# A change to a kernel

A Trainium2 kernel in Tile for eight cores. Each change is traced through the code before it is run; then its result is given, and at the end why.

## The inputs

From the reference program:

~~~python
kernel_name = 'mk_conv_attn_hybrid_d2_conv_nchw512_r2_44bffa'
~~~

The reference program's inputs, by name, type and shape, before any split over the cores:

~~~text
x: bfloat16 [4, 256, 32, 32]
L0_conv_wq: bfloat16 [32, 256]
L0_conv_wk: bfloat16 [32, 256]
L0_conv_wv: bfloat16 [256, 256]
L0_conv_gamma: bfloat16 [1]
L1_attn_gn_scale: bfloat16 [256]
L1_attn_gn_bias: bfloat16 [256]
L1_attn_w_qkv: bfloat16 [256, 768]
L1_attn_b_qkv: bfloat16 [768]
L1_attn_w_proj: bfloat16 [256, 256]
L1_attn_b_proj: bfloat16 [256]
L1_ffn_Wr: bfloat16 [256, 8]
L1_ffn_br: bfloat16 [8]
L1_ffn_W1: bfloat16 [8, 256, 1024]
L1_ffn_b1: bfloat16 [8, 1024]
L1_ffn_W2: bfloat16 [8, 1024, 256]
L1_ffn_b2: bfloat16 [8, 256]
~~~

## The kernel

This version passes the check below. Parts that the changes do not touch are left out, as marked.

~~~python
import numpy as np
from contextlib import ExitStack
from concourse import mybir, bass
from concourse.libnrt import PhysicalAddress, get_dma_mask_from_physical, logical_to_physical_core_id
from concourse.kernels.custom_comms.operand import DstId, remote_transfer
F32 = mybir.dt.float32
BF = mybir.dt.bfloat16
I32 = mybir.dt.int32
I16 = mybir.dt.int16
A = mybir.ActivationFunctionType
ALU = mybir.AluOpType
AX = mybir.AxisListType
PSUM = bass.MemoryType.PSUM
ET = mybir.EngineType
NG = 2
TG = 256
CAP = 64
NS = 8 * CAP
SAFE = 80.0
def input_shard_spec():
    return {"x": (("core_a", "core_b"), None, None, None)}
def bc(ap, axis, n):
    u = ap.unsqueeze(axis)
    shp = list(u.shape)
    shp[axis] = n
    return u.to_broadcast(shp)
def phys_of(arm, logical):
    return logical_to_physical_core_id(logical, arm.node_id_4, trn_type="TRN2")
def send(arm, dst_phys, remote_sem, src, dst, one=False):
    pa = PhysicalAddress.from_phys(dst_phys)
    mask = get_dma_mask_from_physical(arm.pa.phys, dst_phys)
    return remote_transfer(
        dst_ids=[DstId(rid=pa.rid, pnc=pa.pnc)],
        dma_engine_mask=mask & -mask if one else mask,
        remote_sem=remote_sem.sem, src=src, dst=dst)
def n_engines(src_phys, dst_phys):
    return bin(get_dma_mask_from_physical(src_phys, dst_phys)).count("1")
def kernel(tc, ins, outs):
    nc = tc.nc
    ins = {k: v[tuple(slice(None) for _ in v.shape)] for k, v in ins.items()}
    pid = nc.sync.partition_id()
    half = pid % 2
    GROUP = [list(range(8))]
    with ExitStack() as es:
        cp = es.enter_context(tc.tile_pool(name="const", bufs=1))
        wk = es.enter_context(tc.tile_pool(name="work", bufs=2))
        pp = es.enter_context(tc.tile_pool(name="pbuf", bufs=4))
        l0cm = tc.tile_pool(name="l0", bufs=1)
        lp = l0cm.__enter__()
        psS = es.enter_context(tc.tile_pool(name="psS", bufs=2, space=PSUM))
        psA = es.enter_context(tc.tile_pool(name="psA", bufs=2, space=PSUM))
        psG = es.enter_context(tc.tile_pool(name="psG", bufs=2, space=PSUM))
        es.enter_context(tc.manual_schedule(engines={ET.PE, ET.Activation, ET.DVE, ET.SP}))
        def S():
            return psS.tile([128, 2, 512], F32, name="S", tag="S")
        def ACC():
            return psA.tile([128, 512], F32, name="acc", tag="acc")
        def GEN(shape, dt=F32):
            return psG.tile(shape, dt, name="gen", tag="gen")
        mm = nc.tensor.matmul
        nc.scalar.preload_act_table_set("natural_log_exp_and_others")
        wqk_sb = cp.tile([64, 256], BF, name="wqk_sb")
        nc.scalar.dma_start(out=wqk_sb[0:32], in_=ins["L0_conv_wq"])
        nc.scalar.dma_start(out=wqk_sb[32:64], in_=ins["L0_conv_wk"])
        x_sb = lp.tile([128, 2, 1024], BF, name="x_sb")
# ... lines 66 to 68 left out
        wv_sb = cp.tile([128, 2, 256], BF, name="wv_sb")
        nc.scalar.dma_start(out=wv_sb[:], in_=ins["L0_conv_wv"].rearrange("(t p) c -> p t c", p=128))
        gam = cp.tile([128, 1], BF, name="gam")
        nc.scalar.dma_start(out=gam[:], in_=ins["L0_conv_gamma"].unsqueeze(0).to_broadcast([128, 1]))
        wqkv_sb = lp.tile([128, 2, 768], BF, name="wqkv_sb")
        nc.sync.dma_start(out=wqkv_sb[:], in_=ins["L1_attn_w_qkv"].rearrange("(t p) c -> p t c", p=128))
        gns = cp.tile([128, 2], BF, name="gns")
        gnb = cp.tile([128, 2], BF, name="gnb")
        nc.sync.dma_start(out=gns[:], in_=ins["L1_attn_gn_scale"].rearrange("(t p) -> p t", p=128))
        nc.sync.dma_start(out=gnb[:], in_=ins["L1_attn_gn_bias"].rearrange("(t p) -> p t", p=128))
        bq_sb = cp.tile([1, 768], BF, name="bq_sb")
        nc.sync.dma_start(out=bq_sb[:], in_=ins["L1_attn_b_qkv"].unsqueeze(0))
        wp_sb = cp.tile([128, 2, 256], BF, name="wp_sb")
        nc.sync.dma_start(out=wp_sb[:], in_=ins["L1_attn_w_proj"].rearrange("(t p) c -> p t c", p=128))
        bp_sb = cp.tile([1, 256], BF, name="bp_sb")
        nc.sync.dma_start(out=bp_sb[:], in_=ins["L1_attn_b_proj"].unsqueeze(0))
        br_sb = cp.tile([1, 8], BF, name="br_sb")
        nc.sync.dma_start(out=br_sb[:], in_=ins["L1_ffn_br"].unsqueeze(0))
        wr_sb = cp.tile([128, 2, 8], BF, name="wr_sb")
        nc.sync.dma_start(out=wr_sb[:], in_=ins["L1_ffn_Wr"].rearrange("(t p) c -> p t c", p=128))
        b1_sb = cp.tile([8, 1024], BF, name="b1_sb")
        nc.sync.dma_start(out=b1_sb[:], in_=ins["L1_ffn_b1"])
        b2_sb = cp.tile([8, 256], BF, name="b2_sb")
        nc.sync.dma_start(out=b2_sb[:], in_=ins["L1_ffn_b2"])
        W1 = [cp.tile([128, 2, 1024], BF, name=f"w1_{e}") for e in range(8)]
        W2 = [cp.tile([128, 8, 256], BF, name=f"w2_{e}") for e in range(8)]
        def load_w1(e):
            nc.sync.dma_start(out=W1[e][:], in_=ins["L1_ffn_W1"][e].rearrange("(t p) h -> p t h", p=128))
        def load_w2(e):
            nc.sync.dma_start(out=W2[e][:], in_=ins["L1_ffn_W2"][e].rearrange("(t p) c -> p t c", p=128))
        for e in range(7):
            load_w1(e)
        jmp = cp.tile([128, 128], F32, name="jmp")
        nc.gpsimd.iota(jmp[:], pattern=[[1, 128]], base=0, channel_multiplier=-1, allow_small_or_imprecise_dtypes=True)
        warm = cp.tile([128, 512], BF, name="warm")
        nc.vector.memset(warm[:], 0.0)
        onesb = cp.tile([128, 128], BF, name="onesb")
        nc.vector.memset(onesb[:], 1.0)
        quart = cp.tile([128, 1], BF, name="quart")
        nc.vector.memset(quart[:], 0.25)
        eps5 = cp.tile([128, 1], F32, name="eps5")
        nc.vector.memset(eps5[:], 1e-5)
        identb = cp.tile([128, 128], BF, name="identb")
        nc.vector.tensor_scalar(identb[:], jmp[:], 0.0, None, op0=ALU.is_equal)
        identf = cp.tile([128, 128], F32, name="identf")
        nc.vector.tensor_scalar(identf[:], jmp[:], 0.0, None, op0=ALU.is_equal)
        onesf = cp.tile([128, 128], F32, name="onesf")
        nc.vector.memset(onesf[:], 1.0)
        v0 = lp.tile([128, 8, 257], BF, name="v0")
        nc.gpsimd.memset(v0[:, :, 256:257], 1.0)
        mhalf = cp.tile([128, 2], F32, name="mhalf")
        nc.gpsimd.memset(mhalf[:], -0.5)
        jg = cp.tile([128, 16, 8], I32, name="jg")
        nc.gpsimd.iota(jg[:], pattern=[[8, 16], [0, 8]], base=0, channel_multiplier=-1)
        jgf = cp.tile([128, 128], F32, name="jgf")
        nc.gpsimd.tensor_copy(jgf[:], jg[:].rearrange("p a b -> p (a b)"))
        U = cp.tile([128, 128], BF, name="U")
        nc.gpsimd.tensor_scalar(U[:], jmp[:], 0.0, None, op0=ALU.is_gt)
        wr3 = lp.tile([128, 2, 3, 256], BF, name="wr3")
        for k in range(2):
            nc.gpsimd.tensor_copy(wr3[:, k].rearrange("p t (h d) -> p t h d", h=8), wqkv_sb[:, k].rearrange("p (h t d) -> p t h d", h=8, t=3))
        bq3 = cp.tile([1, 3, 256], BF, name="bq3")
        nc.gpsimd.tensor_copy(bq3[:].rearrange("p t (h d) -> p t h d", h=8), bq_sb[:].rearrange("p (h t d) -> p t h d", h=8, t=3))
        iot = cp.tile([128, NS], I16, name="iot")
        nc.gpsimd.iota(iot[:], pattern=[[1, NS]], base=1, channel_multiplier=0)
        eid = cp.tile([128, 8], F32, name="eid")
        nc.gpsimd.iota(eid[:], pattern=[[1, 8]], base=0, channel_multiplier=0, allow_small_or_imprecise_dtypes=True)
        eoff4 = cp.tile([1, 2, 2, 8], BF, name="eoff4")
        nc.gpsimd.memset(eoff4[:], 0.0)
        nc.gpsimd.iota(eoff4[:, 1], pattern=[[0, 2], [CAP, 8]], base=0, channel_multiplier=0, allow_small_or_imprecise_dtypes=True)
        one4 = cp.tile([1, 2, 2, 8], BF, name="one4")
        nc.gpsimd.memset(one4[:], 0.0)
        nc.gpsimd.memset(one4[:, 1], 1.0)
        Ee = cp.tile([8, 8, CAP], F32, name="Ee")
        nc.gpsimd.iota(Ee[:], pattern=[[1, 8], [0, CAP]], base=0, channel_multiplier=-1, allow_small_or_imprecise_dtypes=True)
        E = cp.tile([8, NS], BF, name="E")
        nc.gpsimd.tensor_scalar(E[:], Ee[:].rearrange("p a b -> p (a b)"), 0.0, None, op0=ALU.is_equal)
        v1 = cp.tile([128, 8, 8, 33], BF, name="v1")
        nc.gpsimd.memset(v1[:, :, :, 32:33], 1.0)
        pw = S()
        def dummy(n, i=0, w=512):
            for _ in range(n):
                mm(pw[:, i, 0:w], warm[:, 0:128], warm[:, 0:w], start=True, stop=True, skip_group_check=True)
        dummy(4)
        pt = GEN([128, 2, 64], BF)
        for k in range(2):
            nc.tensor.transpose(pt[:, k], wqk_sb[:, k * 128:(k + 1) * 128], identb[0:64, 0:64])
        wqT = cp.tile([128, 2, 4, 32], BF, name="wqT")
        wkT = cp.tile([128, 2, 4, 32], BF, name="wkT")
        nc.vector.tensor_copy(wkT[:], bc(pt[:, :, 32:64], 2, 4))
        nc.vector.tensor_copy(wqT[:], bc(pt[:, :, 0:32], 2, 4))
        pt2 = GEN([128, 2, 256], BF)
        for k in range(2):
            for o in range(2):
                nc.tensor.transpose(pt2[:, k, o * 128:(o + 1) * 128], wv_sb[:, o, k * 128:(k + 1) * 128], identb[:])
        wvT = cp.tile([128, 2, 256], BF, name="wvT")
        nc.scalar.copy(wvT[:], pt2[:])
        dummy(1)
        qT0 = lp.tile([128, 1024], BF, name="qT0")
        kT0 = lp.tile([128, 512], BF, name="kT0")
        sa = S()
        for k in range(2):
            mm(sa[:, 0], wkT[:, k].rearrange("p a b -> p (a b)"), x_sb[:, k, 0:512], start=(k == 0), stop=(k == 1))
        for k in range(2):
            mm(sa[:, 1], wqT[:, k].rearrange("p a b -> p (a b)"), x_sb[:, k, 0:512], start=(k == 0), stop=(k == 1))
        nc.vector.tensor_copy(kT0[:], sa[:, 0])
        nc.scalar.copy(qT0[:, 0:512], sa[:, 1])
        gq0 = ACC()
        for k in range(2):
            mm(gq0[:], wqT[:, k].rearrange("p a b -> p (a b)"), x_sb[:, k, 512:1024], start=(k == 0), stop=(k == 1))
        nc.scalar.copy(qT0[:, 512:1024], gq0[:])
        gamf = cp.tile([128, 1], F32, name="gamf")
        nc.gpsimd.tensor_copy(gamf[:], gam[:])
        def l0_scores(ip):
            s = S()
            for r in range(2):
                ib = 2 * ip + r
                rg = 32 * (ib % 4)
                mm(s[:, r], qT0[rg:rg + 32, ib * 128:(ib + 1) * 128], kT0[rg:rg + 32, :], start=True, stop=True)
            return s
        def l0_v(ip, eng):
            g = GEN([128, 2, 256])
            for r in range(2):
                ib = 2 * ip + r
                for k in range(2):
                    mm(g[:, r], x_sb[:, k, ib * 128:(ib + 1) * 128], wvT[:, k], start=(k == 0), stop=(k == 1))
            if eng is nc.scalar:
                nc.scalar.activation(v0[:, 2 * ip:2 * ip + 2, 0:256], g[:], A.Copy, scale=gamf[:])
            else:
                nc.vector.tensor_scalar(v0[:, 2 * ip:2 * ip + 2, 0:256], g[:], gamf[:], None, op0=ALU.mult)
        sqq = lp.tile([128, 1024], BF, name="sqq")
        sqk = lp.tile([128, 512], BF, name="sqk")
# ... lines 201 to 210 left out
        nmx = wk.tile([128, 2], F32, name="nmx")
# ... lines 212 to 216 left out
        nm1 = wk.tile([2, 1], F32, name="nm1")
# ... lines 218 to 221 left out
        sh = wk.tile([128, 1], F32, name="sh")
        nc.vector.tensor_scalar(sh[:], pn3[:, 0:1], -0.5, SAFE, op0=ALU.mult, op1=ALU.add)
        shift0 = cp.tile([128, 1], F32, name="shift0")
# ... lines 225 to 227 left out
        xT = lp.tile([128, 4, 256], BF, name="xT")
# ... lines 229 to 233 left out
        g1 = cp.tile([128, 128], F32, name="g1")
        nc.vector.tensor_scalar(g1[:], jgf[:], 0.0, 1.0 / 8192, op0=ALU.is_le, op1=ALU.mult)
        Gm = cp.tile([128, 128], F32, name="Gm")
        nc.vector.scalar_tensor_tensor(Gm[:], jgf[:], -8.0, g1[:], op0=ALU.is_gt, op1=ALU.mult)
        gnsf = cp.tile([128, 2], F32, name="gnsf")
        nc.vector.tensor_copy(gnsf[:], gns[:])
        os_ = [ACC(), ACC(), GEN([128, 512]), GEN([128, 512])]
        for ip in range(4):
            P = pp.tile([128, 2, 512], BF, name="P", tag="P")
# ... lines 243 to 249 left out
        t0 = lp.tile([128, 4, 256], F32, name="t0")
        t1b = lp.tile([128, 4, 256], BF, name="t1b")
        sqt = lp.tile([128, 4, 256], BF, name="sqt")
        base = cp.tile([128, 4, 256], F32, name="base")
        sm = lp.tile([128, 4], F32, name="sm")
        ss = lp.tile([128, 4], F32, name="ss")
        den = lp.tile([128, 4], F32, name="den")
        deni = lp.tile([128, 4], F32, name="deni")
        junk = lp.tile([128, 256], BF, name="junk")
        pw = S()
        for jb in range(4):
            nc.vector.tensor_scalar(den[:, jb:jb + 1], os_[jb][:, 256:257], 1e-30, None, op0=ALU.max)
            nc.vector.reciprocal(deni[:, jb:jb + 1], den[:, jb:jb + 1])
            nc.vector.scalar_tensor_tensor(t0[:, jb], os_[jb][:, 0:256], deni[:, jb:jb + 1], xT[:, jb], op0=ALU.mult, op1=ALU.add, accum_out=sm[:, jb:jb + 1])
            nc.scalar.activation(junk[:], t0[:, jb], A.Square, accum_out=ss[:, jb:jb + 1])
        mean = lp.tile([128, 4], F32, name="mean")
        nc.vector.tensor_scalar(mean[:], sm[:], 1.0 / 256, None, op0=ALU.mult)
        msq = lp.tile([128, 4], F32, name="msq")
        nc.vector.tensor_tensor(msq[:], mean[:], mean[:], op=ALU.mult)
        var = lp.tile([128, 4], F32, name="var")
        nc.vector.scalar_tensor_tensor(var[:], ss[:], 1.0 / 256, msq[:], op0=ALU.mult, op1=ALU.subtract)
        dummy(6)
        rl = lp.tile([128, 4], F32, name="rl")
        nc.scalar.activation(rl[:], var[:], A.Ln, bias=eps5[:])
        rs = lp.tile([128, 4], F32, name="rs")
        nc.scalar.activation(rs[:], rl[:], A.Exp, scale=-0.5)
        nm2 = lp.tile([128, 4], F32, name="nm2")
        nc.vector.scalar_tensor_tensor(nm2[:], mean[:], -1.0, rs[:], op0=ALU.mult, op1=ALU.mult)
        r1 = lp.tile([128, 4], F32, name="r1")
        nc.gpsimd.tensor_scalar(r1[:], rs[:], 1.0, 1.0, op0=ALU.mult, op1=ALU.add)
        for i in range(2):
            nc.vector.tensor_scalar(t1b[:, i], t0[:, i], mean[:, i:i + 1], rs[:, i:i + 1], op0=ALU.subtract, op1=ALU.mult)
            nc.scalar.activation(t1b[:, 2 + i], t0[:, 2 + i], A.Identity, scale=rs[:, 2 + i:3 + i], bias=nm2[:, 2 + i:3 + i])
        for i in range(2):
            nc.vector.tensor_tensor(sqt[:, i], t1b[:, i], t1b[:, i], op=ALU.mult)
            nc.scalar.activation(sqt[:, 2 + i], t1b[:, 2 + i], A.Square)
        hTo = cp.tile([128, 1024], BF, name="hTo")
        hTp = cp.tile([128, 1024], BF, name="hTp")
        sto = cp.tile([128, 4], F32, name="sto")
        stp = cp.tile([128, 4], F32, name="stp")
        pst = ACC()
        gT_ = [GEN([128, 512], BF), GEN([128, 512], BF)]
        order = (0, 2, 1, 3)
        for jb in order:
# ... lines 294 to 305 left out
        with tc.collective(replica_groups=GROUP, shared_outs=[hTp[:], stp[:]], sems=2) as cc:
            for arm in tc.SwitchCoreId([ET.Pool], n=512):
                peer = phys_of(arm, arm.logical ^ 1)
                cc.remote_dma_fused([send(arm, peer, cc.sems[0], sto[:], stp[:], one=True)])
                cc.remote_dma_fused([send(arm, peer, cc.sems[1], hTo[:], hTp[:])])
            cc.wait_inc(cc.sems[0], 1, acquire=[stp[:]])
            got = cc.wait_inc(cc.sems[1], 16, acquire=[hTp[:]])
        for jb in range(4):
            nc.gpsimd.tensor_scalar(base[:, jb], t0[:, jb], r1[:, jb:jb + 1], nm2[:, jb:jb + 1], op0=ALU.mult, op1=ALU.add)
        wrf = cp.tile([128, 2, 8], F32, name="wrf")
        nc.vector.tensor_copy(wrf[:], wr_sb[:])
        pm = GEN([128, 32])
        for k in range(2):
            mm(pm[:, 0:8], onesf[:], wrf[:, k], start=(k == 0), stop=(k == 1), skip_group_check=True)
        mm(pm[:, 8:16], onesb[0:1, :], br_sb[:], start=True, stop=True, skip_group_check=True)
        cm = cp.tile([128, 8], F32, name="cm")
        nc.vector.tensor_scalar(cm[:], pm[:, 0:8], 1.0 / 256, None, op0=ALU.mult)
        brb = cp.tile([128, 8], F32, name="brb")
        nc.vector.tensor_copy(brb[:], pm[:, 8:16])
        wrc = cp.tile([128, 2, 8], F32, name="wrc")
        nc.vector.tensor_tensor(wrc[:], wrf[:], bc(cm[:], 1, 2), op=ALU.subtract)
        gw = GEN([128, 2, 256], BF)
        for k in range(2):
            for c in range(2):
                nc.tensor.transpose(gw[:, c, k * 128:(k + 1) * 128], wp_sb[:, k, c * 128:(c + 1) * 128], identb[:])
        wpTf = lp.tile([128, 2, 256], F32, name="wpTf")
        nc.vector.tensor_copy(wpTf[:], gw[:])
        gb = GEN([128, 8, 8], BF)
        for hb in range(8):
            nc.tensor.transpose(gb[:, hb], b1_sb[:, hb * 128:(hb + 1) * 128], identb[0:8, 0:8])
        b1T = cp.tile([128, 8, 8], BF, name="b1T")
        nc.vector.tensor_copy(b1T[:], gb[:])
        dummy(4)
        gg = ACC()
        ggv = gg[:, 0:4].rearrange("p (k i) -> p k i", k=2)
        mm(gg[:, 0:4], Gm[:], sto[:], start=True, stop=False)
        mm(gg[:, 0:4], Gm[:], stp[:], start=False, stop=True)
        gmu = cp.tile([128, 2, 2], F32, name="gmu")
        nc.vector.tensor_copy(gmu[:], ggv)
        gb_ = cp.tile([128, 2], F32, name="gb_")
        nc.vector.scalar_tensor_tensor(gb_[:], gmu[:, :, 0], -1.0, gmu[:, :, 0], op0=ALU.mult, op1=ALU.mult)
        gvar = cp.tile([128, 2], F32, name="gvar")
        nc.vector.tensor_tensor(gvar[:], gb_[:], gmu[:, :, 1], op=ALU.add)
        gl_ = cp.tile([128, 2], F32, name="gl_")
        nc.scalar.activation(gl_[:], gvar[:], A.Ln, bias=eps5[:])
        grs = cp.tile([128, 2], F32, name="grs")
        nc.scalar.activation(grs[:], gl_[:], A.Exp, scale=-0.5)
        dummy(4)
        W3 = cp.tile([128, 2, 3, 256], BF, name="W3")
        for k in range(2):
            nc.vector.tensor_scalar(W3[:, k, 0:2], wr3[:, k, 0:2], gnsf[:, k:k + 1], grs[:, k:k + 1], op0=ALU.mult, op1=ALU.mult)
        Aa = cp.tile([128, 2], F32, name="Aa")
        nc.vector.tensor_tensor(Aa[:], gnsf[:], grs[:], op=ALU.mult)
        mA = cp.tile([128, 2], F32, name="mA")
        nc.vector.tensor_tensor(mA[:], gmu[:, :, 0], Aa[:], op=ALU.mult)
        Bb = cp.tile([128, 2], BF, name="Bb")
# ... lines 362 to 364 left out
        qT = [cp.tile([128, 512], BF, name=f"qT{g}") for g in range(2)]
        kT = [cp.tile([128, 1024], BF, name=f"kT{g}") for g in range(2)]
        bqk = cp.tile([128, 4], F32, name="bqk")
        vbc = cp.tile([128, 2], BF, name="vbc")
        hTs = (hTo, hTp)
        def hview(ch, k, lo, n):
            return hTs[ch][:, k * 512 + lo:k * 512 + lo + n]
        def biases():
            pb = GEN([128, 6])
            for t in range(3):
                for g in range(2):
                    c = 2 * t + g
                    for k in range(2):
                        mm(pb[:, c:c + 1], wr3[:, k, t, g * 128:(g + 1) * 128], Bb[:, k:k + 1], start=(k == 0), stop=False, skip_group_check=True)
                    mm(pb[:, c:c + 1], bq3[0:1, t, g * 128:(g + 1) * 128], onesb[0:1, 0:1], start=False, stop=True, skip_group_check=True)
            nc.vector.tensor_copy(bqk[:], pb[:, 0:4])
            nc.vector.tensor_copy(vbc[:], pb[:, 4:6])
        def make_q(g):
            gq = GEN([128, 512])
            for k in range(2):
                mm(gq[:], W3[:, k, 0, g * 128:(g + 1) * 128], hview(0, k, 0, 512), start=(k == 0), stop=(k == 1))
            nc.vector.tensor_scalar(qT[g][:], gq[:], bqk[:, g:g + 1], None, op0=ALU.add)
        def make_k(g, ch, eng):
            gk = GEN([128, 512])
            for k in range(2):
                mm(gk[:], W3[:, k, 1, g * 128:(g + 1) * 128], hview(ch, k, 0, 512), start=(k == 0), stop=(k == 1))
            dst = kT[g][:, ch * 512:(ch + 1) * 512]
            if eng is nc.scalar:
                nc.scalar.activation(dst, gk[:], A.Identity, bias=bqk[:, 2 + g:3 + g])
            else:
                nc.vector.tensor_scalar(dst, gk[:], bqk[:, 2 + g:3 + g], None, op0=ALU.add)
        def make_v(ip):
            g = GEN([128, 2, 256])
            for r in range(2):
                b = 2 * ip + r
                for k in range(2):
                    mm(g[:, r], hview(b // 4, k, (b % 4) * 128, 128), W3[:, k, 2], start=(k == 0), stop=(k == 1))
            nc.vector.tensor_copy(v1[:, 2 * ip:2 * ip + 2, :, 0:32], g[:].rearrange("p a (h d) -> p a h d", h=8))
        sk = S()
        sq2 = ACC()
        for k in range(2):
            mm(sk[:, 0], W3[:, k, 1, 0:128], hview(0, k, 0, 512), start=(k == 0), stop=(k == 1))
# ... lines 407 to 411 left out
        nc.scalar.activation(kT[0][:], sk[:].rearrange("p a b -> p (a b)"), A.Identity, bias=bqk[:, 2:3])
        nc.vector.tensor_scalar(qT[0][:], sq2[:], bqk[:, 0:1], None, op0=ALU.add)
        for e in range(8):
            if e == 7:
                load_w1(7)
            load_w2(e)
        SCALE = float(1.0 / np.sqrt(32.0))
        prow = cp.tile([1, 256], BF, name="prow")
        prowc = cp.tile([128, 2], F32, name="prowc")
        baseT = cp.tile([128, 2, 512], F32, name="baseT")
        lb = cp.tile([128, 4, 8], F32, name="lb")
        wpr = cp.tile([128, 2, 2, 8], BF, name="wpr")
        b2bc = cp.tile([128, 4, 256], BF, name="b2bc")
        def prep():
            make_q(1)
            yield
            make_k(1, 0, nc.vector)
            yield
            make_k(1, 1, nc.vector)
            yield
            pr = GEN([128, 512])
            for k in range(2):
                mm(pr[0:1, 0:256], vbc[:, k:k + 1], wp_sb[:, k], start=(k == 0), stop=False, skip_group_check=True)
            mm(pr[0:1, 0:256], onesb[0:1, 0:1], bp_sb[:], start=False, stop=True, skip_group_check=True)
            nc.vector.tensor_copy(prow[:], pr[0:1, 0:256])
            pc = GEN([128, 2])
            for c in range(2):
                for k in range(2):
                    mm(pc[:, c:c + 1], wp_sb[:, k, c * 128:(c + 1) * 128], vbc[:, k:k + 1], start=(k == 0), stop=False, skip_group_check=True)
                mm(pc[:, c:c + 1], bp_sb[0:1, c * 128:(c + 1) * 128], onesb[0:1, 0:1], start=False, stop=True, skip_group_check=True)
            nc.vector.tensor_copy(prowc[:], pc[:])
            yield
            pwr = GEN([128, 2, 8])
            for k in range(2):
                for c in range(2):
                    mm(pwr[:, k], wpTf[:, c, k * 128:(k + 1) * 128], wrc[:, c], start=(c == 0), stop=(c == 1), skip_group_check=True)
            nc.vector.tensor_copy(wpr[:, 0], pwr[:])
            nc.vector.tensor_tensor(wpr[:, 1], pwr[:], wpr[:, 0], op=ALU.subtract)
            yield
            for c in range(2):
                gt = GEN([128, 512])
                for nb in range(4):
                    nc.tensor.transpose(gt[:, nb * 128:(nb + 1) * 128], base[:, nb, c * 128:(c + 1) * 128], identf[:])
                    if nb % 2:
                        yield
                nc.vector.tensor_scalar(baseT[:, c], gt[:], prowc[:, c:c + 1], None, op0=ALU.add)
            pl = GEN([128, 4, 8])
            for nb in range(4):
                for c in range(2):
                    mm(pl[:, nb], baseT[:, c, nb * 128:(nb + 1) * 128], wrc[:, c], start=(c == 0), stop=(c == 1), skip_group_check=True)
            nc.vector.tensor_copy(lb[:], pl[:])
            yield
            for h in range(2):
                gb2 = GEN([128, 2, 256])
                for s in range(2):
                    mm(gb2[:, s], E[:, (2 * h + s) * 128:(2 * h + s + 1) * 128], b2_sb[:], start=True, stop=True, skip_group_check=True)
                nc.vector.tensor_copy(b2bc[:, 2 * h:2 * h + 2], gb2[:])
                yield
        G = [dict(t=t) for t in range(NG)]
        for t in range(NG):
            G[t]["att"] = cp.tile([128, 2, 256], BF, name=f"att{t}")
            G[t]["attT"] = cp.tile([128, 2, 256], BF, name=f"attT{t}")
            G[t]["t2"] = cp.tile([128, 2, 256], F32, name=f"t2_{t}")
            G[t]["t2T"] = cp.tile([128, 2, 256], F32, name=f"t2T_{t}")
            G[t]["DT"] = cp.tile([128, 4, 256], BF, name=f"DT{t}")
            G[t]["ob"] = cp.tile([128, 2, 256], BF, name=f"ob{t}")
        l0cm.__exit__(None, None, None)
        lp2 = es.enter_context(tc.tile_pool(name="late", bufs=1, reuse_waits="tile"))
        for t in range(NG):
            G[t]["hpre"] = lp2.tile([128, 8, 8, CAP], BF, name=f"hpre{t}")
        gTs = lp2.tile([128, 8, 8, CAP], BF, name="gTs")
        every = lp2.tile([128, 7, 2, 2, 256], BF, name="every")
        def norm_group(t, g, ov):
            att = G[t]["att"]
            rc = wk.tile([128, 2, 4], F32, name="arc")
            nc.vector.reciprocal(rc[:], ov[:, :, :, 32])
            for nb in range(2):
                nc.vector.tensor_tensor(att[:, nb, g * 128:(g + 1) * 128].rearrange("p (h d) -> p h d", h=4), ov[:, nb, :, 0:32], bc(rc[:, nb], 2, 32), op=ALU.mult)
        def att_T(t, k):
            ga = GEN([128, 256], BF)
            for nb in range(2):
                nc.tensor.transpose(ga[:, nb * 128:(nb + 1) * 128], G[t]["att"][:, nb, k * 128:(k + 1) * 128], identb[:])
            nc.vector.tensor_copy(G[t]["attT"][:, k], ga[:])
        def front(t):
            d = G[t]
            attT, t2, t2T = d["attT"], d["t2"], d["t2T"]
            att_T(t, 1)
            yield
            gp = GEN([128, 2, 256])
            gl = GEN([128, 2, 8])
            for nb in range(2):
                mm(gp[:, nb], onesb[0:1, :], prow[:], start=True, stop=False, skip_group_check=True)
                for k in range(2):
                    mm(gp[:, nb], attT[:, k, nb * 128:(nb + 1) * 128], wp_sb[:, k], start=False, stop=(k == 1), skip_group_check=True)
            for nb in range(2):
                for k in range(2):
                    for i in range(2):
                        mm(gl[:, nb], attT[:, k, nb * 128:(nb + 1) * 128], wpr[:, i, k], start=(k == 0 and i == 0), stop=(k == 1 and i == 1), skip_group_check=True)
            mv = wk.tile([128, 2, 2], F32, name="fmv")
            rs = wk.tile([128, 2], F32, name="frs")
            for nb in range(2):
                nc.vector.tensor_tensor(t2[:, nb], gp[:, nb], base[:, 2 * t + nb], op=ALU.add)
                bs = wk.tile([128, 6], F32, name="fbs")
                nc.vector.bn_stats(bs[:], t2[:, nb])
                nc.vector.bn_aggr(mv[:, nb], bs[:])
            ve = wk.tile([128, 2], F32, name="ve")
            nc.vector.tensor_scalar(ve[:], mv[:, :, 1], 1e-5, None, op0=ALU.add)
            nc.gpsimd.tensor_tensor(rs[:], ve[:], mhalf[:], op=ALU.pow)
            la = wk.tile([128, 2, 8], F32, name="la")
            nc.vector.tensor_tensor(la[:], gl[:], lb[:, 2 * t:2 * t + 2], op=ALU.add)
            yield
            gpT = GEN([128, 2, 256])
            for c in range(2):
                for k in range(2):
                    mm(gpT[:, c], wp_sb[:, k, c * 128:(c + 1) * 128], attT[:, k], start=(k == 0), stop=(k == 1), skip_group_check=True)
            yield
            lg = wk.tile([128, 2, 8], F32, name="lg")
            for nb in range(2):
                nc.vector.scalar_tensor_tensor(lg[:, nb], la[:, nb], rs[:, nb:nb + 1], brb[:], op0=ALU.mult, op1=ALU.add)
            m8 = wk.tile([128, 2, 8], F32, name="m8")
            i8 = wk.tile([128, 2, 8], mybir.dt.uint32, name="i8")
            oh = wk.tile([128, 2, 8], BF, name="oh")
# ... lines 534 to 538 left out
            xt = wk.tile([128, 2, 256], BF, name="xt")
# ... lines 540 to 549 left out
            ohk = wk.tile([128, 2, 8], F32, name="ohk")
            nc.vector.scalar_tensor_tensor(ohk[:], gx[:, 0], float(CAP), oh[:], op0=ALU.is_lt, op1=ALU.mult)
            gx3 = wk.tile([128, 2, 8], F32, name="gx3")
            slot = wk.tile([128, 2], F32, name="slot")
            nc.vector.tensor_tensor(gx3[:], gx[:, 1], ohk[:], op=ALU.mult)
            nc.vector.tensor_reduce(slot[:], gx3[:], axis=AX.X, op=ALU.add)
            D = wk.tile([128, 2, NS], BF, name="D")
            for nb in range(2):
                nc.vector.tensor_scalar(D[:, nb], iot[:], slot[:, nb:nb + 1], None, op0=ALU.is_equal)
            yield
            xg = wk.tile([128, 2, NS], BF, name="xg")
            for k in range(2):
                g = GEN([128, NS])
                for nb in range(2):
                    mm(g[:], xt[:, nb, k * 128:(k + 1) * 128], D[:, nb], start=(nb == 0), stop=(nb == 1))
                if t == 1 and k == 1:
                    nc.scalar.copy(xg[:, k], g[:])
                else:
                    nc.vector.tensor_copy(xg[:, k], g[:])
                yield
            nc.vector.tensor_tensor(t2T[:], gpT[:], baseT[:, :, t * TG:(t + 1) * TG], op=ALU.add)
            d["xg"] = xg
            d["D"] = D
        def make_DT(t):
            d = G[t]
            gd = GEN([128, 4, 256], BF)
            for sb in range(4):
                for nb in range(2):
                    nc.tensor.transpose(gd[:, sb, nb * 128:(nb + 1) * 128], d["D"][:, nb, sb * 128:(sb + 1) * 128], identb[:])
            nc.vector.tensor_copy(d["DT"][:], gd[:])
        def w1_expert(t, e, g=None):
            d = G[t]
            if g is None:
                g = GEN([128, 8, CAP])
            for hb in range(8):
                for k in range(2):
                    mm(g[:, hb], W1[e][:, k, hb * 128:(hb + 1) * 128], d["xg"][:, k, e * CAP:(e + 1) * CAP], start=(k == 0), stop=(k == 1), skip_group_check=True)
            nc.vector.tensor_tensor(d["hpre"][:, e], g[:], bc(b1T[:, :, e], 2, CAP), op=ALU.add)
        def w1_all(t):
            for e in range(8):
                w1_expert(t, e)
                yield
        def gelu_pair(t, p):
            nc.scalar.activation(gTs[:, 2 * p:2 * p + 2], G[t]["hpre"][:, 2 * p:2 * p + 2], A.Gelu)
        def w2_pair(t, p, gy, first):
            for hb in range(8):
                for r in range(2):
                    e = 2 * p + r
                    mm(gy[64 * r:64 * r + 64, :], gTs[:, e, hb], W2[e][:, hb], start=(hb == 0 and first), stop=(hb == 7), skip_group_check=True)
        def y_pair(t, p, gy, gz):
            d = G[t]
            Y = wk.tile([128, 256], BF, name="Y")
            nc.vector.tensor_tensor(Y[:], gy, b2bc[:, p], op=ALU.add)
            for c in range(2):
                mm(gz[:, c], Y[:, c * 128:(c + 1) * 128], d["DT"][:, p], start=(p == 0 and c == 0), stop=(p == 3), skip_group_check=True)
        def finish_group(t, gz):
            d = G[t]
            for c in range(2):
                nc.vector.tensor_tensor(d["ob"][:, c], gz[:, c], d["t2T"][:, c], op=ALU.add)
        steps = [(t, g, hp, mp) for t in range(NG) for g in range(2) for hp in range(2) for mp in range(4)]
        def scores(i):
            t, g, hp, mp = steps[i]
            s = S()
            for mm_ in range(2):
                for r in range(2):
                    hl = 2 * hp + r
                    m = 2 * mp + mm_
                    mm(s[:, r, mm_ * TG:(mm_ + 1) * TG], kT[g][32 * hl:32 * hl + 32, m * 128:(m + 1) * 128], qT[g][32 * hl:32 * hl + 32, t * TG:(t + 1) * TG], start=True, stop=True, skip_group_check=True)
            return s
        pend = [scores(0), scores(1)]
        fill = []
        ov = None
        def run_fill(n=1):
            for _ in range(n):
                while fill:
                    try:
                        next(fill[0])
                        break
                    except StopIteration:
                        fill.pop(0)
        def late_norm(t, g, o):
            def gen():
                norm_group(t, g, o)
                yield
                if g == 0:
                    att_T(t, 0)
                    yield
            return gen()
        fill.append(prep())
        for i, (t, g, hp, mp) in enumerate(steps):
            if hp == 0 and mp == 0:
                o = ACC()
                ov = o[:, 0:264].rearrange("p (n h d) -> p n h d", n=2, h=4)
            if i < 4:
                make_v(i)
            P = pp.tile([128, 2, 2, TG], BF, name="P", tag="P")
            nc.scalar.activation(P[:].rearrange("p a b c -> p (a b c)"), pend[i][:].rearrange("p a b -> p (a b)"), A.Exp, scale=SCALE)
            if i + 2 < len(steps):
                pend.append(scores(i + 2))
            for r in range(2):
                for mm_ in range(2):
                    hl = 2 * hp + r
                    m = 2 * mp + mm_
                    for nb in range(2):
                        first = hp == 0 and mp == 0 and r == 0 and mm_ == 0 and nb == 0
                        last = hp == 1 and mp == 3 and r == 1 and mm_ == 1 and nb == 1
                        mm(ov[:, nb, hl], P[:, r, mm_, nb * 128:(nb + 1) * 128], v1[:, m, 4 * g + hl], start=first, stop=last, skip_group_check=True)
            if hp == 1 and mp == 3 and not (t == 1 and g == 1):
                gen = late_norm(t, g, ov)
                if fill:
                    fill.insert(1, gen)
                else:
                    fill.append(gen)
                if t == 0 and g == 1:
                    fill += [front(0), iter([make_DT(0)] if False else []), w1_all(0)]
            if i >= 1:
                run_fill(1)
            for _ in range(1 if i < 5 else 2):
                mm(o[:, 264:512], warm[:, 0:128], warm[:, 0:248], start=False, stop=False, skip_group_check=True)
        def back_steps(t, gz):
            for p in range(4):
                gy = ACC()
                w2_pair(t, p, gy[:, 0:256], True)
                yield
                y_pair(t, p, gy[:, 0:256], gz)
                yield
        def w1_pair(t, p):
            s = S()
            for r in range(2):
                w1_expert(t, 2 * p + r, s[:, r].rearrange("p (a b) -> p a b", a=8))
            gelu_pair(t, p)
        norm_group(1, 1, ov)
        while fill:
            run_fill(1)
        for p in range(4):
            gelu_pair(0, p)
        f1 = front(1)
        next(f1)
        make_DT(0)
        next(f1)
        gz0 = S()
        gz0v = gz0[:, 0].rearrange("p (c n) -> p c n", c=2)
        b0 = back_steps(0, gz0v)
        next(f1)
        next(b0)
        next(f1)
        next(b0)
        next(b0)
        next(f1)
        next(b0)
        next(b0)
        next(b0)
        for _ in f1:
            next(b0, None)
        for _ in b0:
            pass
        finish_group(0, gz0v)
        gz1 = S()
        gz1v = gz1[:, 0].rearrange("p (c n) -> p c n", c=2)
        b1 = back_steps(1, gz1v)
        w1_pair(1, 0)
        make_DT(1)
        w1_pair(1, 1)
        for p in range(4):
            next(b1)
            if p + 2 < 4:
                w1_pair(1, p + 2)
            next(b1, None)
        for _ in b1:
            pass
        finish_group(1, gz1v)
        ovw = outs[0].rearrange("b (k p) h w -> p b k (h w)", p=128)
        with tc.collective(replica_groups=GROUP, shared_outs=[every[:]], sems=14, stream="out") as cc:
            for t in range(NG):
                ob = G[t]["ob"]
                for arm in tc.SwitchCoreId([ET.Pool, ET.SP], n=512):
                    rank = arm.logical % 8
                    root = phys_of(arm, arm.logical - rank)
                    if rank:
                        cc.remote_dma_fused([send(arm, root, cc.sems[7 * t + rank - 1], ob[:], every[:, rank - 1, t])])
                    else:
                        if t == 0:
                            cc.wait_entry_barrier(synchronizes=[every[:]])
# ... lines 733 to 738 left out
~~~

## The check

Each version is built for the chip and then run in the instruction-level simulator with its race detector on. The run must end, and the outputs must be finite and agree with the reference within bounds. A version can fail by a data race, a semaphore race, a deadlock, NaN or inf, wrong values, a read of memory that it has not written, or a refusal by the build. The simulator fills memory that was never written with NaN and refuses most reads of bytes that still belong to an earlier tile. Tile gives a tile its slot at its first write; tiles of one tag take their slots in the order in which the code first writes them, while other ready work may be reordered; a deadlock over slots is found when the kernel is built.

## Change 1, to the kernel above

~~~diff
--- before.py
+++ after.py
@@ -149,7 +149,7 @@
         def dummy(n, i=0, w=512):
             for _ in range(n):
                 mm(pw[:, i, 0:w], warm[:, 0:128], warm[:, 0:w], start=True, stop=True, skip_group_check=True)
-        dummy(4)
+        dummy(5)
         pt = GEN([128, 2, 64], BF)
         for k in range(2):
             nc.tensor.transpose(pt[:, k], wqk_sb[:, k * 128:(k + 1) * 128], identb[0:64, 0:64])
@@ -157,6 +157,7 @@
         wkT = cp.tile([128, 2, 4, 32], BF, name="wkT")
         nc.vector.tensor_copy(wkT[:], bc(pt[:, :, 32:64], 2, 4))
         nc.vector.tensor_copy(wqT[:], bc(pt[:, :, 0:32], 2, 4))
+        dummy(2)
         pt2 = GEN([128, 2, 256], BF)
         for k in range(2):
             for o in range(2):
@@ -171,14 +172,14 @@
             mm(sa[:, 0], wkT[:, k].rearrange("p a b -> p (a b)"), x_sb[:, k, 0:512], start=(k == 0), stop=(k == 1))
         for k in range(2):
             mm(sa[:, 1], wqT[:, k].rearrange("p a b -> p (a b)"), x_sb[:, k, 0:512], start=(k == 0), stop=(k == 1))
+        gamf = cp.tile([128, 1], F32, name="gamf")
+        nc.vector.tensor_copy(gamf[:], gam[:])
         nc.vector.tensor_copy(kT0[:], sa[:, 0])
         nc.scalar.copy(qT0[:, 0:512], sa[:, 1])
         gq0 = ACC()
         for k in range(2):
             mm(gq0[:], wqT[:, k].rearrange("p a b -> p (a b)"), x_sb[:, k, 512:1024], start=(k == 0), stop=(k == 1))
         nc.scalar.copy(qT0[:, 512:1024], gq0[:])
-        gamf = cp.tile([128, 1], F32, name="gamf")
-        nc.gpsimd.tensor_copy(gamf[:], gam[:])
         def l0_scores(ip):
             s = S()
             for r in range(2):
@@ -268,7 +269,7 @@
         nc.vector.tensor_tensor(msq[:], mean[:], mean[:], op=ALU.mult)
         var = lp.tile([128, 4], F32, name="var")
         nc.vector.scalar_tensor_tensor(var[:], ss[:], 1.0 / 256, msq[:], op0=ALU.mult, op1=ALU.subtract)
-        dummy(6)
+        dummy(10)
         rl = lp.tile([128, 4], F32, name="rl")
         nc.scalar.activation(rl[:], var[:], A.Ln, bias=eps5[:])
         rs = lp.tile([128, 4], F32, name="rs")
@@ -335,7 +336,22 @@
             nc.tensor.transpose(gb[:, hb], b1_sb[:, hb * 128:(hb + 1) * 128], identb[0:8, 0:8])
         b1T = cp.tile([128, 8, 8], BF, name="b1T")
         nc.vector.tensor_copy(b1T[:], gb[:])
-        dummy(4)
+        b2bc = cp.tile([128, 4, 256], BF, name="b2bc")
+        for h in range(2):
+            gb2 = ACC()
+            gb2v = gb2[:].rearrange("p (s c) -> p s c", s=2)
+            for i in range(2):
+                mm(gb2v[:, i], E[:, (2 * h + i) * 128:(2 * h + i + 1) * 128], b2_sb[:], start=True, stop=True, skip_group_check=True)
+            nc.scalar.copy(b2bc[:, 2 * h:2 * h + 2], gb2v)
+        wpr = cp.tile([128, 2, 2, 8], BF, name="wpr")
+        pwr = GEN([128, 2, 8])
+        for k in range(2):
+            for c in range(2):
+                mm(pwr[:, k], wpTf[:, c, k * 128:(k + 1) * 128], wrc[:, c], start=(c == 0), stop=(c == 1), skip_group_check=True)
+        nc.vector.tensor_copy(wpr[:, 0], pwr[:])
+        nc.vector.tensor_tensor(wpr[:, 1], pwr[:], wpr[:, 0], op=ALU.subtract)
+        gate = cp.tile([128, 4], F32, name="gate")
+        nc.sync.dma_start(out=gate[:], in_=stp[:])
         gg = ACC()
         ggv = gg[:, 0:4].rearrange("p (k i) -> p k i", k=2)
         mm(gg[:, 0:4], Gm[:], sto[:], start=True, stop=False)
@@ -420,53 +436,40 @@
         prowc = cp.tile([128, 2], F32, name="prowc")
         baseT = cp.tile([128, 2, 512], F32, name="baseT")
         lb = cp.tile([128, 4, 8], F32, name="lb")
-        wpr = cp.tile([128, 2, 2, 8], BF, name="wpr")
-        b2bc = cp.tile([128, 4, 256], BF, name="b2bc")
         def prep():
             make_q(1)
-            yield
+            yield 1024
             make_k(1, 0, nc.vector)
-            yield
+            yield 1024
             make_k(1, 1, nc.vector)
-            yield
+            yield 1024
             pr = GEN([128, 512])
             for k in range(2):
                 mm(pr[0:1, 0:256], vbc[:, k:k + 1], wp_sb[:, k], start=(k == 0), stop=False, skip_group_check=True)
             mm(pr[0:1, 0:256], onesb[0:1, 0:1], bp_sb[:], start=False, stop=True, skip_group_check=True)
             nc.vector.tensor_copy(prow[:], pr[0:1, 0:256])
+            yield 512
             pc = GEN([128, 2])
             for c in range(2):
                 for k in range(2):
                     mm(pc[:, c:c + 1], wp_sb[:, k, c * 128:(c + 1) * 128], vbc[:, k:k + 1], start=(k == 0), stop=False, skip_group_check=True)
                 mm(pc[:, c:c + 1], bp_sb[0:1, c * 128:(c + 1) * 128], onesb[0:1, 0:1], start=False, stop=True, skip_group_check=True)
             nc.vector.tensor_copy(prowc[:], pc[:])
-            yield
-            pwr = GEN([128, 2, 8])
-            for k in range(2):
-                for c in range(2):
-                    mm(pwr[:, k], wpTf[:, c, k * 128:(k + 1) * 128], wrc[:, c], start=(c == 0), stop=(c == 1), skip_group_check=True)
-            nc.vector.tensor_copy(wpr[:, 0], pwr[:])
-            nc.vector.tensor_tensor(wpr[:, 1], pwr[:], wpr[:, 0], op=ALU.subtract)
-            yield
+            yield 0
             for c in range(2):
                 gt = GEN([128, 512])
                 for nb in range(4):
                     nc.tensor.transpose(gt[:, nb * 128:(nb + 1) * 128], base[:, nb, c * 128:(c + 1) * 128], identf[:])
-                    if nb % 2:
-                        yield
-                nc.vector.tensor_scalar(baseT[:, c], gt[:], prowc[:, c:c + 1], None, op0=ALU.add)
+                    if nb == 3:
+                        nc.vector.tensor_scalar(baseT[:, c], gt[:], prowc[:, c:c + 1], None, op0=ALU.add)
+                    yield 0
             pl = GEN([128, 4, 8])
             for nb in range(4):
                 for c in range(2):
                     mm(pl[:, nb], baseT[:, c, nb * 128:(nb + 1) * 128], wrc[:, c], start=(c == 0), stop=(c == 1), skip_group_check=True)
-            nc.vector.tensor_copy(lb[:], pl[:])
-            yield
-            for h in range(2):
-                gb2 = GEN([128, 2, 256])
-                for s in range(2):
-                    mm(gb2[:, s], E[:, (2 * h + s) * 128:(2 * h + s + 1) * 128], b2_sb[:], start=True, stop=True, skip_group_check=True)
-                nc.vector.tensor_copy(b2bc[:, 2 * h:2 * h + 2], gb2[:])
-                yield
+                if nb == 3:
+                    nc.vector.tensor_copy(lb[:], pl[:])
+                yield 0
         G = [dict(t=t) for t in range(NG)]
         for t in range(NG):
             G[t]["att"] = cp.tile([128, 2, 256], BF, name=f"att{t}")
@@ -509,11 +512,13 @@
                         mm(gl[:, nb], attT[:, k, nb * 128:(nb + 1) * 128], wpr[:, i, k], start=(k == 0 and i == 0), stop=(k == 1 and i == 1), skip_group_check=True)
             mv = wk.tile([128, 2, 2], F32, name="fmv")
             rs = wk.tile([128, 2], F32, name="frs")
+            bs = wk.tile([128, 2, 6], F32, name="fbs")
             for nb in range(2):
                 nc.vector.tensor_tensor(t2[:, nb], gp[:, nb], base[:, 2 * t + nb], op=ALU.add)
-                bs = wk.tile([128, 6], F32, name="fbs")
-                nc.vector.bn_stats(bs[:], t2[:, nb])
-                nc.vector.bn_aggr(mv[:, nb], bs[:])
+            for nb in range(2):
+                nc.vector.bn_stats(bs[:, nb], t2[:, nb])
+            for nb in range(2):
+                nc.vector.bn_aggr(mv[:, nb], bs[:, nb])
             ve = wk.tile([128, 2], F32, name="ve")
             nc.vector.tensor_scalar(ve[:], mv[:, :, 1], 1e-5, None, op0=ALU.add)
             nc.gpsimd.tensor_tensor(rs[:], ve[:], mhalf[:], op=ALU.pow)
@@ -570,25 +575,27 @@
             nc.vector.tensor_tensor(t2T[:], gpT[:], baseT[:, :, t * TG:(t + 1) * TG], op=ALU.add)
             d["xg"] = xg
             d["D"] = D
-        def make_DT(t):
+        def make_DT(t, eng):
             d = G[t]
             gd = GEN([128, 4, 256], BF)
             for sb in range(4):
                 for nb in range(2):
                     nc.tensor.transpose(gd[:, sb, nb * 128:(nb + 1) * 128], d["D"][:, nb, sb * 128:(sb + 1) * 128], identb[:])
-            nc.vector.tensor_copy(d["DT"][:], gd[:])
-        def w1_expert(t, e, g=None):
+            if eng is nc.scalar:
+                nc.scalar.copy(d["DT"][:], gd[:])
+            else:
+                nc.vector.tensor_copy(d["DT"][:], gd[:])
+        def w1_all(t):
+            make_DT(t, nc.vector)
+            yield 1024
             d = G[t]
-            if g is None:
+            for e in range(8):
                 g = GEN([128, 8, CAP])
-            for hb in range(8):
-                for k in range(2):
-                    mm(g[:, hb], W1[e][:, k, hb * 128:(hb + 1) * 128], d["xg"][:, k, e * CAP:(e + 1) * CAP], start=(k == 0), stop=(k == 1), skip_group_check=True)
-            nc.vector.tensor_tensor(d["hpre"][:, e], g[:], bc(b1T[:, :, e], 2, CAP), op=ALU.add)
-        def w1_all(t):
-            for e in range(8):
-                w1_expert(t, e)
-                yield
+                for hb in range(8):
+                    for k in range(2):
+                        mm(g[:, hb], W1[e][:, k, hb * 128:(hb + 1) * 128], d["xg"][:, k, e * CAP:(e + 1) * CAP], start=(k == 0), stop=(k == 1), skip_group_check=True)
+                nc.vector.tensor_tensor(d["hpre"][:, e], g[:], bc(b1T[:, :, e], 2, CAP), op=ALU.add)
+                yield 1024
         def gelu_pair(t, p):
             nc.scalar.activation(gTs[:, 2 * p:2 * p + 2], G[t]["hpre"][:, 2 * p:2 * p + 2], A.Gelu)
         def w2_pair(t, p, gy, first):
@@ -596,12 +603,9 @@
                 for r in range(2):
                     e = 2 * p + r
                     mm(gy[64 * r:64 * r + 64, :], gTs[:, e, hb], W2[e][:, hb], start=(hb == 0 and first), stop=(hb == 7), skip_group_check=True)
-        def y_pair(t, p, gy, gz):
-            d = G[t]
-            Y = wk.tile([128, 256], BF, name="Y")
-            nc.vector.tensor_tensor(Y[:], gy, b2bc[:, p], op=ALU.add)
+        def y_pair(t, p, Y, gz):
             for c in range(2):
-                mm(gz[:, c], Y[:, c * 128:(c + 1) * 128], d["DT"][:, p], start=(p == 0 and c == 0), stop=(p == 3), skip_group_check=True)
+                mm(gz[:, c], Y[:, c * 128:(c + 1) * 128], G[t]["DT"][:, p], start=(p == 0 and c == 0), stop=(p == 3), skip_group_check=True)
         def finish_group(t, gz):
             d = G[t]
             for c in range(2):
@@ -620,13 +624,15 @@
         fill = []
         ov = None
         def run_fill(n=1):
+            cols = 0
             for _ in range(n):
                 while fill:
                     try:
-                        next(fill[0])
+                        cols += next(fill[0]) or 0
                         break
                     except StopIteration:
                         fill.pop(0)
+            return cols
         def late_norm(t, g, o):
             def gen():
                 norm_group(t, g, o)
@@ -656,36 +662,46 @@
                         mm(ov[:, nb, hl], P[:, r, mm_, nb * 128:(nb + 1) * 128], v1[:, m, 4 * g + hl], start=first, stop=last, skip_group_check=True)
             if hp == 1 and mp == 3 and not (t == 1 and g == 1):
                 gen = late_norm(t, g, ov)
-                if fill:
-                    fill.insert(1, gen)
-                else:
-                    fill.append(gen)
+                fill.insert(0, gen)
                 if t == 0 and g == 1:
-                    fill += [front(0), iter([make_DT(0)] if False else []), w1_all(0)]
+                    fill += [front(0), w1_all(0)]
+            cols = 1024 if i < 4 else 0
             if i >= 1:
-                run_fill(1)
-            for _ in range(1 if i < 5 else 2):
+                cols += run_fill(1)
+            for _ in range(2 if cols < 250 else 1 if cols < 500 else 0):
                 mm(o[:, 264:512], warm[:, 0:128], warm[:, 0:248], start=False, stop=False, skip_group_check=True)
         def back_steps(t, gz):
+            gys = []
             for p in range(4):
                 gy = ACC()
                 w2_pair(t, p, gy[:, 0:256], True)
+                Y = wk.tile([128, 256], BF, name="Y")
+                nc.vector.tensor_tensor(Y[:], gy[:, 0:256], b2bc[:, p], op=ALU.add)
+                gys.append(Y)
                 yield
-                y_pair(t, p, gy[:, 0:256], gz)
+                y_pair(t, p, gys[p], gz)
                 yield
         def w1_pair(t, p):
+            d = G[t]
             s = S()
+            sv = s[:].rearrange("p r (a b) -> p r a b", a=8)
             for r in range(2):
-                w1_expert(t, 2 * p + r, s[:, r].rearrange("p (a b) -> p a b", a=8))
+                e = 2 * p + r
+                for hb in range(8):
+                    for k in range(2):
+                        mm(sv[:, r, hb], W1[e][:, k, hb * 128:(hb + 1) * 128], d["xg"][:, k, e * CAP:(e + 1) * CAP], start=(k == 0), stop=(k == 1), skip_group_check=True)
+            nc.vector.tensor_tensor(d["hpre"][:, 2 * p:2 * p + 2], sv, bc(b1T[:, :, 2 * p:2 * p + 2].rearrange("p h e -> p e h"), 3, CAP), op=ALU.add)
             gelu_pair(t, p)
         norm_group(1, 1, ov)
         while fill:
             run_fill(1)
         for p in range(4):
             gelu_pair(0, p)
+        pw = S()
+        dummy(3)
         f1 = front(1)
         next(f1)
-        make_DT(0)
+        dummy(1)
         next(f1)
         gz0 = S()
         gz0v = gz0[:, 0].rearrange("p (c n) -> p c n", c=2)
@@ -698,17 +714,19 @@
         next(f1)
         next(b0)
         next(b0)
+        next(f1)
+        next(f1)
+        next(b0)
         next(b0)
         for _ in f1:
-            next(b0, None)
-        for _ in b0:
             pass
-        finish_group(0, gz0v)
         gz1 = S()
         gz1v = gz1[:, 0].rearrange("p (c n) -> p c n", c=2)
         b1 = back_steps(1, gz1v)
         w1_pair(1, 0)
-        make_DT(1)
+        next(b0)
+        finish_group(0, gz0v)
+        make_DT(1, nc.scalar)
         w1_pair(1, 1)
         for p in range(4):
             next(b1)
~~~

### Trace

1. Hunks in order.
 - `dummy(5)`, `dummy(2)`, `dummy(10)`: more zero matmuls into `pw` (tag S, 2 slots of two banks).
 - `gamf` moves up and goes from GpSimd to VectorE.
 - After `b1T`: `dummy(4)` is removed; `b2bc` is built from two ACC tiles, `wpr` from a GEN tile; a new `gate` DMA reads `stp`.
 - `prep` loses `wpr` and `b2bc`, and yields column counts at other points.
 - `front`: `bs` becomes `[128, 2, 6]`.
 - `make_DT` takes an engine and is called in `w1_all`; `Y` moves into `back_steps`.
 - `run_fill` returns columns; `late_norm` goes to index 0 of `fill`; the dummy count follows `cols`.
 - `w1_pair` does one add over two banks.
 - The tail gets a new `pw = S()`, other `next` counts, and `w1_pair(1, 0)` before `finish_group(0, gz0v)`.

2. Early dummies. The first `pw` takes one S slot and `sa` the other; `dummy(2)` comes before `sa`'s first write. `warm` is set by memset before. `gamf` is written on VectorE from `gam`, loaded on the ScalarE queue, ahead of any `l0_v` call. The bf16-to-fp32 `[128,1]` copy is legal. VectorE merely waits for that load, which does not depend on VectorE.

3. ACC slots around `b2bc`. First-write order is `os_[0]`, `os_[1]`, `pst`, `gb2`, `gb2`, `gg`, with two slots. Could PE wait on a slot held by something later? `os_` is read in the `t0` loop. The reads of `pst` are in lines left out, but `sto` goes out in the collective, which is written before. `gg` needs the first `gb2` freed by `nc.scalar.copy(b2bc[:, 2 * h:2 * h + 2], gb2v)`, which precedes the ScalarE `Ln` on `gvar`. No cycle. `E` (GpSimd) and `b2_sb` (DMA) are written earlier. Two `start=True` writes share one bank; the Trainium skill on PSUM says `first_mm` clears bits and not data, and neither half accumulates afterwards, so both survive.

4. `wpr`. `wpTf` and `wrc` are written by VectorE above the new place; `pwr` holds both k halves, each finished before the next start. The subtraction has one PSUM input (`pwr`) and one SBUF input (`wpr[:, 0]`), which is legal. The read of `wpTf`, an `l0` tile, now falls before `l0cm.__exit__`.

5. `gate`. `nc.sync.dma_start(out=gate[:], in_=stp[:])` reads bytes a peer writes. Are they ordered? `cc.wait_inc(cc.sems[0], 1, acquire=[stp[:]])` stands before it and acquires exactly these bytes. It holds the SP queue, so `load_w1(7)` and all `load_w2` wait for the exchange. Does the exchange need any of those? It sends `sto` and `hTo`, made from layer 0, and its sends are issued in a Pool arm. No cycle. `gate` is 16 bytes per partition and nobody reads it.

6. Main loop by hand. i=1: `make_q(1)`; i=2, 3: `make_k`; `scores(8)`, the first reader of `qT[1]` and `kT[1]`, is issued at i=6. i=4: `pr`; i=5: `pc`; i=6: `gt` nb=0. At i=7, `fill.insert(0, gen)` puts `norm_group(0,0)` in front; i=8: `att_T(0,0)`; i=9..11: nb=1..3 and `baseT[:, 0]`. GEN has two slots: `gt` holds one across i=7 and 8 while `ga` takes the other. It fits.

7. i=12..14: second `gt`, nb=0..2. i=15: `norm_group(0,1)`; `front(0)` and `w1_all(0)` are appended. i=16: that generator ends, nb=3 and `baseT[:, 1]`. i=17..20: `pl`, `lb` at the last. i=21: `front(0)` starts, so `prow`, `lb`, `wpr` and `attT` half 0 exist. i=22: `gp` and `gl`, both read in that segment. i=23: `norm_group(1,0)`; i=24: `att_T(1,0)` takes a GEN slot that VectorE frees. i=25: `gpT`. The insertion therefore falls before `gpT` opens.

8. ACC in the loop. The third `o` (i=16) needs the first `o` freed: norm at i=7. The fourth (i=24) needs the second: norm at i=15. At i=7 two dummies write `o[:, 264:512]` after `norm_group` read the same bank. Is that a bank conflict? Tile orders accesses to one bank by two engines within a tensor, so PE waits for VectorE, and VectorE waits only on earlier PE work. Columns 264:512 are never read, so a smaller dummy count leaves no unwritten read.

9. `run_fill`: `next(fill[0]) or 0` covers the `None` of `front` and `late_norm`. `w1_all(0)` runs only after `front(0)` ended, and `front` sets `d["D"]` and `d["xg"]` at its end, so `make_DT` finds them. The `[128, 4, 256]` bf16 tile is 2048 bytes, one bank.

10. `bs`: `bn_stats` fills `bs[:, nb]` for both nb before `bn_aggr` reads each. Same values.

11. `w1_pair` shapes. `sv` is `[128, 2, 8, 64]`; `hpre[:, 2p:2p+2]` matches; `b1T` slice rearranged is `[128, 2, 8]`, broadcast at axis 3 to 64. That is three free dimensions beside the partition, one PSUM input, a two-bank read as the `Exp` also makes. It is the same sum as before, element by element.

12. Tail counts. `b0` has 8 yields. The calls are f1, b0, f1, b0, b0, f1, b0, b0, f1, f1, b0, b0: seven on `b0`, ending after the `w2_pair` and `Y` of p=3. The later `next(b0)` is the eighth, `y_pair(0, 3)`, which still yields. `f1` gets 2+3+2 = 7 calls. Printed yields of `front` are six: after `att_T`, `la`, `gpT`, `D`, and two for `xg`. A seventh would have to sit in the left-out lines 534 to 549 (partly left out: front); without one the seventh `next` would raise StopIteration. The printed lines do not settle it.

13. S slots in the tail. First writes: `pw`, `gz0`, s(1,0), s(1,1), s(1,2), `gz1`, s(1,3). s(1,0) takes `pw`'s slot, free after `dummy(1)`. s(1,1) follows the VectorE add on s(1,0). s(1,2) needs `gz0`, and `finish_group(0, gz0v)` stands before it; `gz1`, first written in the second `next(b1)`, follows s(1,1). s(1,3) follows s(1,2). Each release comes from work written earlier.

14. `gTs` has one copy: `gelu_pair(1, 0)` overwrites pair 0 after `w2_pair(0, 0)` read it, and all four reads of group 0 are issued before. `Y` has two slots and each tile is read one step later. `make_DT(1, nc.scalar)` precedes `y_pair(1, 0)`, and `gpT` is released by `for _ in f1`.

15. Weighing. No fault is found in the printed lines. The riskiest new access is the `gate` read of `stp`, closed by `acquire=[stp[:]]`; the riskiest order is S in the tail, closed by `finish_group(0, gz0v)` ahead of `w1_pair(1, 2)`. The open point is the yield count of `front`. The forecast is that the version passes.

Verdict before the run: it passes the check (chance of passing: 82 in 100).

### Result

The version passed the check.

## Why change 1 passed

A near version deadlocked:

~~~text
concourse.bass_interp.DeadlockException: Deadlock detected!
Tile acc_1999 (needed by I-2007, InstMatmult from kernel.py::662) is waiting for a slot of tag 'acc' (without tag= or offset=, a tile's tag is its name) of pool 'psA' (bufs=2); all of that tag's slots are held by acc_1669, acc_1848.
If the tiles on a line above must be live at the same time, raise bufs= for their tag or give some of them another tag.
Core 0, ins I-2008, InstMatmult from kernel.py::662 deadlocked waiting for instruction I-2007, InstMatmult from kernel.py::662 to start in instruction I-2008
[cut]
~~~

From that version to this one:

~~~diff
--- before.py
+++ after.py
@@ -663,8 +663,5 @@
             if hp == 1 and mp == 3 and not (t == 1 and g == 1):
                 gen = late_norm(t, g, ov)
-                if fill:
-                    fill.insert(1, gen)
-                else:
-                    fill.append(gen)
+                fill.insert(0, gen)
                 if t == 0 and g == 1:
                     fill += [front(0), w1_all(0)]
~~~

The easiest place to break was tag `acc`: two slots, and `o = ACC()` opens a third loop tile at i=16. Its first matmul needs `norm_group(0, 0)` to have read the first tile.

`prep` now has 17 yields: 5, then 8 for `gt`, then 4 for `pl`. Here `fill.insert(0, gen)` puts the norm at the head, so `norm_group(0, 0)` is issued at i=7 and `norm_group(0, 1)` at i=15.

The near version's `fill.insert(1, gen)` left `prep` in front until i=17. `norm_group(0, 1)` came at i=18 and `norm_group(0, 0)` at i=19. The third tile's matmul stood ahead of the last `pl` matmuls on TensorE. VectorE's `lb` copy waited for those, and both norms stood behind that copy. The message shows this: `acc_1999` waits while `acc_1669` and `acc_1848` hold both slots. These are the first two loop tiles: counting every tile and instruction that the code writes in trips 0 to 7 and 8 to 15 gives 179 and 151, the gaps between the three numbers, and line 662 is the `mm(ov[:, nb, hl], ...)` of the loop.

The first kernel also had `fill.insert(1, gen)`. Its `prep` had 12 yields, so `norm_group(0, 0)` came at i=13 and `norm_group(0, 1)` at i=15, both in time.

The rule comes from the code and the message: under `manual_schedule` a slot's last reader must not be queued behind work that waits, directly or through another engine's order, for the slot's next tile.

On a chip. No chip run of this version is shown, and a pass in the simulator leaves that open.

The trace in hindsight. The forecast was right. Steps 6 to 8 decided it: insertion at index 0, the norm at i=7 and i=15, the third `o` at i=16 and the fourth at i=24. One sentence of step 5 is false as written: "It holds the SP queue" follows `cc.wait_inc`, which by default only declares that the semaphore will gain a count and holds no engine. What waits on the SP queue is the `gate` DMA, a later read of the acquired `stp`, so the loads behind it still wait and the step's conclusion stands. Step 15 ranked the `gate` read and the S order as riskiest and left out `acc`, where the near version broke, though step 8 had closed it. Step 12 left a doubt on unprinted lines: seven `next(f1)` calls against six printed yields. The pass settles it, since a seventh yield must lie in the part of `front` left out. Step 3 also rested on left-out lines for the reads of `pst`.

To carry over. When a change alters how many yields a filler generator has, recount the loop trip at which each queued reader frees its PSUM slot, and compare it with the trip whose first write needs that slot on an engine kept in written order.
